# A change to a kernel

A Trainium2 kernel in Tile for eight cores. Each change is traced through the code before it is run; then its result is given, and at the end why.

## The inputs

From the reference program:

~~~python
kernel_name = 'mk_seq_postln_d1_jaxref_r4_6d01df'
~~~

The reference program's inputs, by name, type and shape, before any split over the cores:

~~~text
L0_attn_x: bfloat16 [16, 512, 256]
L0_attn_Wq: bfloat16 [256, 256]
L0_attn_bq: bfloat16 [256]
L0_attn_Wk: bfloat16 [256, 256]
L0_attn_bk: bfloat16 [256]
L0_attn_Wv: bfloat16 [256, 256]
L0_attn_bv: bfloat16 [256]
L0_attn_Wo: bfloat16 [256, 256]
L0_attn_bo: bfloat16 [256]
L0_ffn_wqkv: bfloat16 [2, 256, 1536]
L0_ffn_q_scale: bfloat16 [2, 64]
L0_ffn_k_scale: bfloat16 [2, 64]
L0_ffn_wo: bfloat16 [2, 512, 256]
L0_ffn_ln_g: bfloat16 [2, 256]
L0_ffn_ln_b: bfloat16 [2, 256]
L0_ffn_w1: bfloat16 [2, 256, 1364]
L0_ffn_b1: bfloat16 [2, 1364]
L0_ffn_w2: bfloat16 [2, 682, 256]
L0_ffn_b2: bfloat16 [2, 256]
~~~

## The kernel

This version passes the check below.

~~~python
import math
import numpy as np
import ml_dtypes
import concourse.bass as bass
from concourse import mybir
BF = mybir.dt.bfloat16
F32 = mybir.dt.float32
ACT = mybir.ActivationFunctionType
ALU = mybir.AluOpType
AX = mybir.AxisListType
EXPSET = "natural_log_exp_and_others"
def input_shard_spec():
    return {"L0_attn_x": (("core_a", "core_b", "hbm"), None, None)}
def _rope_tables():
    half = np.arange(0, 64, 2, dtype=np.float32)
    inv = 1.0 / 10000.0 ** (half / 64)
    t = np.arange(512, dtype=np.float32)
    fr = t[None, :] * inv[:, None]
    base = (half + 0.4 * 64) / (1.4 * 64)
    power = (t - 256) / 64.0
    sc = base[:, None] ** power[None, :]
    tabs = [np.cos(fr) * sc, np.sin(fr) * sc, np.cos(fr) / sc, np.sin(fr) / sc]
    full = np.stack([np.tile(a, (4, 1)) for a in tabs], axis=1)
    return np.ascontiguousarray(full.astype(ml_dtypes.bfloat16))
def _mats():
    eye = np.eye(128, dtype=np.float32)
    cen = np.eye(256, dtype=np.float32) - 1.0 / 256
    cen = cen.reshape(2, 128, 256).transpose(1, 0, 2).reshape(128, 512)
    one = np.full((128, 128), 1.0 / 256, np.float32)
    blk = np.kron(np.eye(4, dtype=np.float32), np.ones((32, 32), np.float32))
    neg = np.where(np.arange(128)[None, :] < np.arange(128)[:, None], -1e4, 0.0).astype(np.float32)
    return np.ascontiguousarray(np.concatenate([eye, cen, one, blk, neg], axis=1).astype(ml_dtypes.bfloat16))
def kernel(tc, ins, outs):
    nc = tc.nc
    out = outs[0]
    NS = mybir.DependencyInfo(mybir.DependencyClass.NoSync, mybir.DependencyReason.DATA)
    MT = [(m * 128, min(128, 682 - m * 128)) for m in range(6)]
    def after(inst, prevs):
        for p in prevs:
            tc.add_manual_dep(inst.ins, p.ins.name, NS, reason="order")
        return inst
    with tc.sbuf_pool(name="const", bufs=1) as cp, tc.psum_pool(name="ps", bufs=1) as ps, \
            tc.sbuf_pool(name="rot", bufs=2) as rp:
        def sc_tile(shape=(128, 2, 512), dt=F32):
            return ps.tile(list(shape), dt, tag="sc", bufs=2, name="sc")
        def mm_tile(shape=(128, 512), dt=F32):
            return ps.tile(list(shape), dt, tag="mm", bufs=4, name="mm")
        def b10(name):
            return rp.tile([128, 2, 512], BF, name=name, tag="b10", bufs=5)
        def f5(name):
            return rp.tile([128, 512], F32, name=name, tag="f5", bufs=3)
        def b5(name):
            return rp.tile([128, 512], BF, name=name, tag="b5", bufs=4)
        def big(shape, name):
            return rp.tile(shape, BF, name=name, tag="E", bufs=6)
        def ot_tile(shape, name):
            return rp.tile(shape, BF, name=name, tag="ot", bufs=4)
        xn = cp.tile([128, 8, 256], BF, name="xn")
        xsrc = ins["L0_attn_x"][:, :, :].rearrange("b (k p) e -> p (b k) e", p=128)
        mats = cp.tile([128, 1024], BF, name="mats")
        msrc = nc.inline_tensor(_mats(), name="matsc")
        wnat = ot_tile([128, 4, 2, 256], "wnat")
        pA = cp.tile([16, 128], BF, name="pA")
        pB = cp.tile([48, 128], BF, name="pB")
        bvr = cp.tile([1, 256], BF, name="bvr")
        nc.vector.memset(pA[:], 0.0)
        nc.vector.memset(pB[:], 0.0)
        def wsrc4(nm):
            return ins["L0_attn_" + nm][:, :].rearrange("(t p) e -> p t e", p=128)
        nc.sync.dma_start(out=xn[:, 0:2], in_=xsrc[:, 0:2])
        nc.scalar.dma_start(out=mats[:, 0:128], in_=msrc[:, 0:128])
        nc.scalar.dma_start(out=xn[:, 2:4], in_=xsrc[:, 2:4])
        nc.sync.dma_start(out=wnat[:, 0], in_=wsrc4("Wq"))
        nc.scalar.dma_start(out=wnat[:, 1], in_=wsrc4("Wk"))
        for j, nm in enumerate(["bq", "bk"]):
            [nc.sync, nc.scalar][j].dma_start(
                out=pA[4 * j:4 * j + 4].rearrange("g (i r) -> g i r", r=32)[:, :, 0:16],
                in_=ins["L0_attn_" + nm][:].rearrange("(g i d) -> g i d", g=4, i=4))
        nc.sync.dma_start(out=wnat[:, 2], in_=wsrc4("Wv"))
        nc.scalar.dma_start(out=pA[8:10], in_=ins["L0_attn_bo"][:].rearrange("(t p) -> t p", p=128))
        nc.sync.dma_start(out=bvr[:], in_=ins["L0_attn_bv"][:].rearrange("(o n) -> o n", o=1))
        nc.scalar.dma_start(out=wnat[:, 3], in_=wsrc4("Wo"))
        nc.sync.dma_start(out=xn[:, 4:8], in_=xsrc[:, 4:8])
        nc.scalar.dma_start(out=mats[:, 128:1024], in_=msrc[:, 128:1024])
        for j, nm in enumerate(["q_scale", "k_scale"]):
            nc.sync.dma_start(
                out=pB[4 * j:4 * j + 4].rearrange("q (i r) -> q i r", r=32),
                in_=ins["L0_ffn_" + nm][:, :].flatten().rearrange("(q r) -> q r", r=32).unsqueeze(1)
                .to_broadcast([4, 4, 32]))
        for r0, nm in ((8, "b2"), (12, "ln_g"), (16, "ln_b")):
            nc.sync.dma_start(out=pB[r0:r0 + 4],
                              in_=ins["L0_ffn_" + nm][:, :].flatten().rearrange("(q p) -> q p", p=128))
        for l in range(2):
            for hf in range(2):
                r0 = 20 + l * 12 + hf * 6
                nc.sync.dma_start(out=pB[r0:r0 + 5],
                                  in_=ins["L0_ffn_b1"][l, hf * 682:hf * 682 + 640].rearrange("(m p) -> m p", p=128))
                nc.sync.dma_start(out=pB[r0 + 5:r0 + 6, 0:42],
                                  in_=ins["L0_ffn_b1"][l, hf * 682 + 640:hf * 682 + 682].rearrange("(o n) -> o n", o=1))
        rope = big([128, 4, 512], "rope")
        nc.sync.dma_start(out=rope[:], in_=nc.inline_tensor(_rope_tables(), name="ropec")[:, :, :])
        wv2 = cp.tile([128, 2, 2, 512], BF, name="wv2")
        wqk = cp.tile([128, 2, 2, 4, 2, 4, 32], BF, name="wqk")
        wo2 = cp.tile([128, 2, 4, 256], BF, name="wo2")
        w1 = cp.tile([128, 2, 2, 1364], BF, name="w1")
        w2 = cp.tile([128, 2, 6, 256], BF, name="w2")
        ident = mats[:, 0:128]
        cen = mats[:, 128:640].rearrange("p (t e) -> p t e", t=2)
        ones = mats[:, 640:768]
        blk = mats[:, 768:896]
        neg = mats[:, 896:1024].unsqueeze(1).to_broadcast([128, 2, 128])
        one_r = cp.tile([1, 128], BF, name="one_r")
        nc.vector.memset(one_r[:], 1.0)
        nc.scalar.preload_act_table_set(EXPSET)
        x0 = cp.tile([128, 2, 2, 512], BF, name="x0")
        def load_xT(b):
            for t in range(2):
                pt = mm_tile(dt=BF)
                for k in range(4):
                    nc.tensor.transpose(pt[:, k * 128:(k + 1) * 128], xn[:, b * 4 + k, t * 128:(t + 1) * 128], ident)
                nc.vector.tensor_copy(x0[:, t, b], pt[:])
        wT = rp.tile([128, 2, 2, 4, 4, 32], BF, name="wT", tag="hid", bufs=2)
        nc.gpsimd.memset(wT[:, 0], 0.0)
        nc.gpsimd.memset(wT[:, 1], 0.0)
        wvT = cp.tile([128, 2, 256], BF, name="wvT")
        woP = b10("woP")
        woPv = woP[:].rearrange("p t (g i d) -> p t g i d", g=4, i=4)
        woT = cp.tile([128, 4, 256], BF, name="woT")
        def w_T(j):
            for et in range(2):
                pt = mm_tile((128, 256), BF)
                for ot in range(2):
                    nc.tensor.transpose(pt[:, ot * 128:(ot + 1) * 128], wnat[:, j, ot, et * 128:(et + 1) * 128], ident)
                if j < 2:
                    nc.vector.tensor_copy(wT[:, j, et, :, :, 0:16], pt[:].rearrange("p (g i d) -> p g i d", g=4, i=4))
                else:
                    nc.vector.tensor_copy(wvT[:, et], pt[:])
        load_xT(0)
        w_T(0)
        w_T(1)
        colA = cp.tile([128, 16], F32, name="colA")
        colAb = cp.tile([128, 16], BF, name="colAb")
        pt = mm_tile((128, 16), BF)
        nc.tensor.transpose(pt[:, 0:16], pA[:], ident[0:16, 0:16])
        nc.vector.tensor_copy(colA[:], pt[:])
        x1 = cp.tile([128, 2, 2, 514], BF, name="x1")
        xa = cp.tile([128, 2, 2, 514], BF, name="xa")
        x2 = cp.tile([128, 2, 2, 514], BF, name="x2")
        def rstd_of(sq, b_eps=1e-5):
            v = mm_tile()
            for t in range(2):
                nc.tensor.matmul(v[:], lhsT=ones, rhs=sq[:, t], start=t == 0, stop=t == 1)
            ve = f5("ve")
            nc.vector.tensor_scalar(ve[:], v[:], b_eps, None, ALU.add)
            lv = f5("lv")
            nc.scalar.activation(lv[:], ve[:], ACT.Ln)
            r = b5("rstd")
            nc.scalar.activation(r[:], lv[:], ACT.Exp, scale=-0.5)
            return r
        def projA(b):
            qk = []
            vv = rp.tile([128, 4, 16, 32], BF, name="vv", tag="v", bufs=3)
            nc.gpsimd.memset(vv[:], 0.0)
            for g in range(4):
                t = rp.tile([128, 2, 512], BF, name="qk", tag="q", bufs=8)
                for j in range(2):
                    p = mm_tile()
                    for et in range(2):
                        nc.tensor.matmul(p[:], lhsT=wT[:, j, et, g].rearrange("p i d -> p (i d)"),
                                         rhs=x0[:, et, b], start=et == 0, stop=et == 1)
                    nc.vector.tensor_scalar(t[:, j], p[:], colA[:, j * 4 + g:j * 4 + g + 1], None, ALU.add)
                qk.append(t)
            if b == 0:
                w_T(2)
            for k in range(4):
                p = mm_tile((128, 256))
                for et in range(2):
                    nc.tensor.matmul(p[:], lhsT=x0[:, et, b, k * 128:(k + 1) * 128], rhs=wvT[:, et],
                                     start=et == 0, stop=False)
                nc.tensor.matmul(p[:], lhsT=one_r[:, 0:128], rhs=bvr[:], start=False, stop=True)
                nc.vector.tensor_copy(vv[:, k, :, 0:16], p[:].rearrange("p (h d) -> p h d", d=16))
            return qk, vv
        def attnA(qk, vv):
            oT = ot_tile([128, 4, 512], "oT")
            for qh in range(2):
                qsl = slice(qh * 256, qh * 256 + 256)
                es = []
                for k in range(4):
                    e = big([128, 2, 2, 2, 2, 256], "E")
                    ef = e[:].rearrange("p a v u g q -> p (a v u g) q")
                    for a in range(2):
                        for v in range(2):
                            s = sc_tile((128, 2, 2, 256))
                            for g2 in range(2):
                                for u in range(2):
                                    i = 2 * v + u
                                    g = 2 * a + g2
                                    pp = slice(32 * i, 32 * i + 32)
                                    nc.tensor.matmul(s[:, u, g2], lhsT=qk[g][pp, 1, k * 128:(k + 1) * 128],
                                                     rhs=qk[g][pp, 0, qsl], start=True, stop=True)
                            nc.scalar.activation(e[:, a, v].rearrange("p u g q -> p (u g q)"),
                                                 s[:].rearrange("p u g q -> p (u g q)"), ACT.Exp, scale=0.25)
                    z = mm_tile((128, 256))
                    for h in range(16):
                        nc.tensor.matmul(z[:], lhsT=ident, rhs=ef[:, h], start=h == 0, stop=h == 15)
                    lz = rp.tile([128, 256], F32, name="lz", tag="lz", bufs=2)
                    nc.scalar.activation(lz[:], z[:], ACT.Ln)
                    r = rp.tile([128, 256], BF, name="rz", tag="rz", bufs=2)
                    nc.scalar.activation(r[:], lz[:], ACT.Exp, scale=-1.0)
                    for hh in range(2):
                        sl = slice(hh * 8, hh * 8 + 8)
                        nc.vector.tensor_tensor(ef[:, sl], ef[:, sl], r[:].unsqueeze(1).to_broadcast([128, 8, 256]),
                                                ALU.mult)
                    es.append(e)
                for gp in range(2):
                    o = mm_tile((128, 2, 256))
                    for g2 in range(2):
                        g = gp * 2 + g2
                        for k in range(4):
                            for i in range(4):
                                nc.tensor.matmul(o[32 * i:32 * i + 32, g2], lhsT=vv[:, k, g * 4 + i],
                                                 rhs=es[k][:, gp, i // 2, i % 2, g2], start=k == 0, stop=k == 3)
                    nc.vector.tensor_copy(oT[:, gp * 2:gp * 2 + 2, qsl], o[:])
            return oT
        def postA(b, oT):
            y = sc_tile()
            for t in range(2):
                ts = slice(t * 128, t * 128 + 128)
                for g in range(4):
                    nc.tensor.matmul(y[:, t], lhsT=woT[:, g, ts], rhs=oT[:, g], start=g == 0, stop=False)
                for ek in range(2):
                    nc.tensor.matmul(y[:, t], lhsT=cen[:, ek, ts], rhs=x0[:, ek, b], start=False, stop=ek == 1)
            xc = b10("xc")
            sq = b10("sq")
            for t in range(2):
                nc.vector.tensor_scalar(xc[:, t], y[:, t], cbo[:, t:t + 1], None, ALU.add)
            nc.scalar.activation(sq[:], xc[:], ACT.Square)
            r = rstd_of(sq)
            nc.vector.tensor_tensor(x1[:, :, b, 2:514], xc[:], r[:].unsqueeze(1).to_broadcast([128, 2, 512]),
                                    ALU.mult)
        pj0 = projA(0)
        load_xT(1)
        for t in (x1, xa, x2):
            nc.gpsimd.memset(t[:, :, :, 0:2], 0.0)
        nc.gpsimd.memset(woP[:], 0.0)
        nc.gpsimd.tensor_copy(woPv[:, :, :, :, 0:16], wnat[:, 3].rearrange("p t (g i d) -> p t g i d", g=4, i=4))
        for l in range(2):
            wsrc = ins["L0_ffn_wqkv"][l].rearrange("(t p) n -> p t n", p=128)
            for et in range(2):
                wst = b10("wst")
                nc.sync.dma_start(out=wst[:].rearrange("p a b -> p (a b)"), in_=wsrc[:, et, 0:1024])
                src = wst[:].rearrange("p a (s i f r) -> p (a s) i f r", s=2, i=4, f=2)
                for hf in range(2):
                    nc.gpsimd.tensor_copy(wqk[:, l, et, :, hf], src[:, :, :, hf])
            nc.sync.dma_start(out=wv2[:, l], in_=wsrc[:, :, 1024:1536])
            nc.sync.dma_start(out=wo2[:, l], in_=ins["L0_ffn_wo"][l].rearrange("(t p) n -> p t n", p=128))
            nc.sync.dma_start(out=w1[:, l], in_=ins["L0_ffn_w1"][l].rearrange("(t p) n -> p t n", p=128))
            nc.sync.dma_start(out=w2[:, l, 0:5], in_=ins["L0_ffn_w2"][l, 0:640].rearrange("(t p) n -> p t n", p=128))
            nc.sync.dma_start(out=w2[0:42, l, 5], in_=ins["L0_ffn_w2"][l, 640:682])
        cbo = cp.tile([128, 2], F32, name="cbo")
        colB = cp.tile([128, 48], F32, name="colB")
        colBb = cp.tile([128, 48], BF, name="colBb")
        crow = cp.tile([1, 256], BF, name="crow")
        tabs = cp.tile([128, 2, 2, 2, 2, 512], BF, name="tabs")
        b1c = cp.tile([128, 2, 12], F32, name="b1c")
        w2m = cp.tile([128, 6], F32, name="w2m")
        def prepA():
            nc.vector.tensor_copy(colAb[:], colA[:])
            p = mm_tile((128, 2))
            for t in range(2):
                for ek in range(2):
                    nc.tensor.matmul(p[:, t:t + 1], lhsT=cen[:, ek, t * 128:t * 128 + 128], rhs=colAb[:, 8 + ek:9 + ek],
                                     start=ek == 0, stop=ek == 1)
            nc.vector.tensor_copy(cbo[:], p[:])
            for g in range(4):
                p = mm_tile((128, 256))
                for t in range(2):
                    nc.tensor.matmul(p[:], lhsT=woPv[:, t, g].rearrange("p i d -> p (i d)"), rhs=cen[:, t],
                                     start=t == 0, stop=t == 1)
                nc.vector.tensor_copy(woT[:, g], p[:])
        def prepB():
            p = mm_tile((128, 48), BF)
            nc.tensor.transpose(p[:, 0:48], pB[:], ident[0:48, 0:48])
            nc.vector.tensor_copy(colB[:], p[:])
            nc.vector.tensor_copy(colBb[:], p[:])
            for l in range(2):
                for j in range(2):
                    for hf in range(2):
                        s_own = colB[:, j * 4 + l * 2 + hf:j * 4 + l * 2 + hf + 1]
                        s_oth = colB[:, j * 4 + l * 2 + 1 - hf:j * 4 + l * 2 + 2 - hf]
                        nc.vector.tensor_scalar(tabs[:, l, j, 0, hf], rope[:, 2 * j], s_own, None, ALU.mult)
                        nc.vector.tensor_scalar(tabs[:, l, j, 1, hf], rope[:, 2 * j + 1], s_oth,
                                                -1.0 if hf == 0 else 1.0, ALU.mult, ALU.mult)
        def prepF(l):
            bp = mm_tile((128, 12))
            for hf in range(2):
                for m, (m0, mn) in enumerate(MT):
                    c0 = hf * 682 + m0
                    for t in range(2):
                        nc.tensor.matmul(bp[0:mn, hf * 6 + m:hf * 6 + m + 1], lhsT=w1[:, l, t, c0:c0 + mn],
                                         rhs=colBb[:, 16 + l * 2 + t:17 + l * 2 + t], start=t == 0, stop=t == 1)
            for hf in range(2):
                a, c = hf * 6, 20 + l * 12 + hf * 6
                nc.vector.tensor_tensor(b1c[:, l, a:a + 5], bp[:, a:a + 5], colB[:, c:c + 5], ALU.add)
                nc.vector.tensor_tensor(b1c[0:42, l, a + 5:a + 6], bp[0:42, a + 5:a + 6], colB[0:42, c + 5:c + 6],
                                        ALU.add)
            for t in range(2):
                nc.vector.tensor_scalar(w1[:, l, t], w1[:, l, t], colB[:, 12 + l * 2 + t:13 + l * 2 + t], None,
                                        ALU.mult)
        def prepL():
            p = mm_tile((128, 256))
            for t in range(2):
                nc.tensor.matmul(p[0:1], lhsT=colBb[:, 10 + t:11 + t], rhs=cen[:, t], start=t == 0, stop=t == 1)
            nc.vector.tensor_copy(crow[:], p[0:1])
            for n, ks in ((128, slice(0, 5)), (42, slice(5, 6))):
                nc.vector.tensor_reduce(out=w2m[0:n, ks], in_=w2[0:n, 1, ks], axis=AX.X, op=ALU.add)
                nc.vector.tensor_scalar(w2m[0:n, ks], w2m[0:n, ks], 1.0 / 256, None, ALU.mult)
            for k in range(6):
                n = MT[k][1]
                nc.vector.tensor_scalar(w2[0:n, 1, k], w2[0:n, 1, k], w2m[0:n, k:k + 1], None, ALU.subtract)
        def hview(xt, ek, b, a=0, n=512):
            s = 2 if ek == 0 else 1
            return xt[:, ek, b, s + a:s + a + n]
        def qkrot(l, xt, b):
            res = {}
            for g in range(2):
                for j in range(2):
                    p = sc_tile()
                    for hf in range(2):
                        for et in range(2):
                            nc.tensor.matmul(p[:, hf], lhsT=wqk[:, l, et, 2 * j + g, hf].rearrange("p i r -> p (i r)"),
                                             rhs=hview(xt, et, b), start=et == 0, stop=et == 1)
                    sq = b10("sqq")
                    nc.scalar.activation(sq[:], p[:], ACT.Square)
                    ss = mm_tile()
                    for hf in range(2):
                        nc.tensor.matmul(ss[:], lhsT=blk, rhs=sq[:, hf], start=hf == 0, stop=hf == 1)
                    lv = f5("lvq")
                    nc.scalar.activation(lv[:], ss[:], ACT.Ln, scale=65536.0)
                    iv = b5("ivq")
                    nc.scalar.activation(iv[:], lv[:], ACT.Exp, scale=-0.5)
                    qn = b10("qn")
                    for hf in range(2):
                        nc.vector.scalar_tensor_tensor(qn[:, hf], iv[:], 1e12 / 256.0, p[:, hf], ALU.min, ALU.mult)
                    pa = b10("pa")
                    pb = b10("pb")
                    nc.vector.tensor_tensor(pa[:], qn[:], tabs[:, l, j, 0], ALU.mult)
                    for hf in range(2):
                        nc.vector.tensor_tensor(pb[:, hf], qn[:, 1 - hf], tabs[:, l, j, 1, hf], ALU.mult)
                    q = rp.tile([128, 2, 512], BF, tag="q", bufs=8, name="q")
                    nc.vector.tensor_tensor(q[:], pa[:], pb[:], ALU.add)
                    res[(g, j)] = q
            return res
        def vproj(l, xt, b):
            vt = rp.tile([128, 4, 8, 65], BF, name="vt", tag="v", bufs=3)
            nc.gpsimd.memset(vt[:, :, :, 64:65], 1.0)
            for k in range(4):
                p = mm_tile()
                for et in range(2):
                    nc.tensor.matmul(p[:], lhsT=hview(xt, et, b, k * 128, 128), rhs=wv2[:, l, et],
                                     start=et == 0, stop=et == 1)
                nc.scalar.activation(vt[:, k, :, 0:64], p[:].rearrange("p (h d) -> p h d", d=64), ACT.Copy)
            return vt
        def attnB(qs, vt):
            ot = ot_tile([128, 4, 512], "ot")
            for g in range(2):
                e = big([128, 4, 4, 256], "eB")
                for kp in range(2):
                    for ip in range(2):
                        s = sc_tile()
                        for i2 in range(2):
                            sv = s[:, i2].rearrange("p (k q) -> p k q", k=2)[:, :, 0:128]
                            nc.tensor.matmul(sv, lhsT=ident, rhs=neg, start=True, stop=False,
                                             skip_group_check=True)
                        for kk in range(2):
                            kb = kp * 2 + kk
                            w = 256 if kb < 3 else 128
                            for hf in range(2):
                                for i2 in range(2):
                                    pp = slice(32 * (ip * 2 + i2), 32 * (ip * 2 + i2) + 32)
                                    nc.tensor.matmul(s[:, i2, kk * 256:kk * 256 + w],
                                                     lhsT=qs[(g, 1)][pp, hf, kb * 128:kb * 128 + 128],
                                                     rhs=qs[(g, 0)][pp, hf, kb * 128:kb * 128 + w],
                                                     start=False, stop=kk == 1 and hf == 1,
                                                     skip_group_check=True)
                        n = 512 if kp == 0 else 384
                        ev = e[:, ip * 2:ip * 2 + 2, kp * 2:kp * 2 + 2].rearrange("p i k q -> p i (k q)")[:, :, 0:n]
                        nc.scalar.activation(ev, s[:, :, 0:n], ACT.Exp, scale=8.0 * 65536.0)
                for i in range(4):
                    nc.gpsimd.affine_select(out=e[:, i, 0:3, 128:256], in_=e[:, i, 0:3, 128:256],
                                            pattern=[[0, 3], [-1, 128]], compare_op=ALU.is_ge, fill=0.0, base=0,
                                            channel_multiplier=1)
                for w in range(4):
                    o = mm_tile((128, 4, 65))
                    for i in range(4):
                        h = g * 4 + i
                        nc.tensor.matmul(o[:, i], lhsT=e[:, i, w, 0:128], rhs=vt[:, w, h],
                                         start=True, stop=w == 0)
                        if w > 0:
                            nc.tensor.matmul(o[:, i], lhsT=e[:, i, w - 1, 128:256], rhs=vt[:, w - 1, h],
                                             start=False, stop=True)
                    r = rp.tile([128, 4], F32, name="rb", tag="rb", bufs=4)
                    nc.vector.reciprocal(r[:], o[:, :, 64])
                    nc.vector.tensor_tensor(
                        ot[:, w, g * 256:(g + 1) * 256].rearrange("p (i d) -> p i d", d=64), o[:, :, 0:64],
                        r[:].unsqueeze(2).to_broadcast([128, 4, 64]), ALU.mult)
            return ot
        def woB(l, b, ot, xt, xo):
            oTb = ot_tile([128, 4, 512], "oTb")
            for c in range(4):
                pt = mm_tile(dt=BF)
                for w in range(4):
                    nc.tensor.transpose(pt[:, w * 128:(w + 1) * 128], ot[:, w, c * 128:(c + 1) * 128], ident)
                nc.vector.tensor_copy(oTb[:, c], pt[:])
            for t in range(2):
                ts = slice(t * 128, t * 128 + 128)
                y = mm_tile()
                for c in range(4):
                    nc.tensor.matmul(y[:], lhsT=wo2[:, l, c, ts], rhs=oTb[:, c], start=c == 0, stop=c == 3)
                nc.vector.tensor_tensor(xo[:, t, b, 2:514], y[:], xt[:, t, b, 2:514], ALU.add)
        def lnB(b, xi):
            hc = sc_tile()
            for t in range(2):
                for ek in range(2):
                    nc.tensor.matmul(hc[:, t], lhsT=cen[:, ek, t * 128:t * 128 + 128], rhs=hview(xi, ek, b),
                                     start=ek == 0, stop=ek == 1)
            sq = b10("sq")
            nc.scalar.activation(sq[:], hc[:], ACT.Square)
            r = rstd_of(sq)
            hn = rp.tile([128, 2, 512], BF, tag="hn", bufs=2, name="hn")
            nc.vector.tensor_tensor(hn[:], hc[:], r[:].unsqueeze(1).to_broadcast([128, 2, 512]), ALU.mult)
            return hn
        def w1mm(l, hn, c0, mn):
            p = mm_tile()
            for t in range(2):
                nc.tensor.matmul(p[0:mn], lhsT=w1[:, l, t, c0:c0 + mn], rhs=hn[:, t], start=t == 0, stop=t == 1)
            return p
        def ffn1(l, b, hn):
            hid = rp.tile([128, 6, 512], BF, tag="hid", bufs=2, name="hid")
            nc.vector.memset(hid[:, 5], 0.0)
            for m, (m0, mn) in enumerate(MT):
                p = w1mm(l, hn, 682 + m0, mn)
                if m % 2:
                    nc.vector.tensor_scalar(hid[0:mn, m], p[0:mn], b1c[0:mn, l, 6 + m:7 + m], None, ALU.add)
                else:
                    nc.scalar.activation(hid[0:mn, m], p[0:mn], ACT.Identity, bias=b1c[0:mn, l, 6 + m:7 + m])
            with tc.high_priority():
                gi = nc.scalar.activation(hid[:], hid[:], ACT.Gelu)
                after(nc.scalar.preload_act_table_set(EXPSET), [gi])
            for m, (m0, mn) in enumerate(MT):
                p = w1mm(l, hn, m0, mn)
                nc.vector.scalar_tensor_tensor(hid[0:mn, m], p[0:mn], b1c[0:mn, l, m:m + 1], hid[0:mn, m],
                                               ALU.add, ALU.mult)
            return hid
        def ffn2(b, hid, xi, xo):
            for t in range(2):
                ts = slice(t * 128, t * 128 + 128)
                y = mm_tile()
                for m, (m0, mn) in enumerate(MT):
                    nc.tensor.matmul(y[:], lhsT=w2[0:mn, 0, m, ts], rhs=hid[0:mn, m], start=m == 0, stop=m == 5)
                nc.vector.scalar_tensor_tensor(xo[:, t, b, 2:514], y[:], colB[:, 8 + t:9 + t], xi[:, t, b, 2:514],
                                               ALU.add, ALU.add)
        def attn(l, b, xt, xo):
            qs = qkrot(l, xt, b)
            vt = vproj(l, xt, b)
            ot = attnB(qs, vt)
            woB(l, b, ot, xt, xo)
        fin = xn
        dst = out[:, :, :].rearrange("(c b) (k p) e -> p c (b k) e", c=8, p=128)
        def last(b, hid):
            for kp in range(2):
                ys = []
                mv = rp.tile([128, 2, 2], F32, name="mv")
                for k2 in range(2):
                    k = kp * 2 + k2
                    y = mm_tile((128, 256))
                    ys.append(y)
                    tsl = slice(k * 128, k * 128 + 128)
                    for m, (m0, mn) in enumerate(MT):
                        nc.tensor.matmul(y[:], lhsT=hid[0:mn, m, tsl], rhs=w2[0:mn, 1, m], start=m == 0, stop=False)
                    for t in range(2):
                        nc.tensor.matmul(y[:], lhsT=xa[:, t, b, 2 + k * 128:130 + k * 128], rhs=cen[:, t],
                                         start=False, stop=False)
                        nc.tensor.matmul(y[:], lhsT=x1[:, t, b, 2 + k * 128:130 + k * 128], rhs=cen[:, t],
                                         start=False, stop=False)
                    nc.tensor.matmul(y[:], lhsT=one_r[:, 0:128], rhs=crow[:], start=False, stop=True)
                    st = rp.tile([128, 6], F32, name="st")
                    nc.vector.bn_stats(out=st[:], in_=y[:])
                    nc.vector.bn_aggr(out=mv[:, k2], in_=st[:])
                ve = rp.tile([128, 2], F32, name="vef")
                nc.vector.tensor_scalar(ve[:], mv[:, :, 1], 1e-5, None, ALU.add)
                lv = rp.tile([128, 2], F32, name="lvf")
                nc.scalar.activation(lv[:], ve[:], ACT.Ln)
                rs = rp.tile([128, 2], F32, name="rsf")
                nc.scalar.activation(rs[:], lv[:], ACT.Exp, scale=-0.5)
                for k2 in range(2):
                    nc.vector.tensor_scalar(fin[:, b * 4 + kp * 2 + k2], ys[k2][:], mv[:, k2, 0:1], rs[:, k2:k2 + 1],
                                            ALU.subtract, ALU.mult)
        def sends(pieces):
            ev = [big([128, 8, 512], "ev") for _ in pieces]
            with tc.collective(replica_groups=[list(range(8))], shared_outs=[e[:] for e in ev],
                               sems=len(pieces)) as cc:
                for i, s in enumerate(pieces):
                    inc = cc.remote_dma_broadcast_einops(
                        ev[i][:], fin[:, 2 * s:2 * s + 2].rearrange("p k e -> p (k e)"), remote_sem=cc.sems[i],
                        repeat="R p f -> S p R f")
                    cc.wait_inc(cc.sems[i], inc, acquire=[ev[i][:]])
            for i, s in enumerate(pieces):
                for k in range(2):
                    [nc.sync, nc.scalar][k].dma_start(
                        out=dst[:, :, 2 * s + k], in_=ev[i][:].rearrange("p c (k e) -> p c k e", k=2)[:, :, k])
        prepA()
        oT = attnA(*pj0)
        pj1 = projA(1)
        postA(0, oT)
        prepB()
        oT = attnA(*pj1)
        attn(0, 0, x1, xa)
        prepF(0)
        hid = ffn1(0, 0, lnB(0, xa))
        ffn2(0, hid, xa, x2)
        postA(1, oT)
        attn(0, 1, x1, xa)
        prepF(1)
        prepL()
        hid = ffn1(0, 1, lnB(1, xa))
        ffn2(1, hid, xa, x2)
        attn(1, 0, x2, xa)
        hid = ffn1(1, 0, lnB(0, xa))
        last(0, hid)
        sends([0, 1])
        attn(1, 1, x2, xa)
        hid = ffn1(1, 1, lnB(1, xa))
        last(1, hid)
        sends([2, 3])
~~~

## The check

Each version is built for the chip and then run in the instruction-level simulator with its race detector on. The run must end, and the outputs must be finite and agree with the reference within bounds. A version can fail by a data race, a semaphore race, a deadlock, NaN or inf, wrong values, a read of memory that it has not written, or a refusal by the build. The simulator fills memory that was never written with NaN and refuses most reads of bytes that still belong to an earlier tile. Tile gives a tile its slot at its first write; tiles of one tag take their slots in the order in which the code first writes them, while other ready work may be reordered; a deadlock over slots is found when the kernel is built. The race detector takes semaphore waits and drains, with what follows from them, as order. Queue order serves between TensorE's matmuls and transposes, except in the row-tile case below; on another engine it does not order a compute instruction's write after an earlier compute instruction's read, whatever the distance. It also counts as data races, when nothing orders them, two engines on one PSUM bank and 32-partition quadrant, reads included; two matmuls from different row tiles of one tiling mode into one bank and quadrant; and two Pool instructions in which different Q7 cores both read or both write the same 16 partitions, the cores being counted from each operand's start partition. A wait on an engine's compute instruction covers its earlier compute instructions. Most reads of SBUF or PSUM bytes last written under another tensor's name are refused, padding included.

## Change 1, to the kernel above

~~~diff
--- before.py
+++ after.py
@@ -112,13 +112,13 @@
         one_r = cp.tile([1, 128], BF, name="one_r")
         nc.vector.memset(one_r[:], 1.0)
         nc.scalar.preload_act_table_set(EXPSET)
-        x0 = cp.tile([128, 2, 2, 512], BF, name="x0")
+        x0 = [cp.tile([128, 2, 512], BF, name=f"x0_{_}") for _ in range(2)]
         def load_xT(b):
             for t in range(2):
                 pt = mm_tile(dt=BF)
                 for k in range(4):
                     nc.tensor.transpose(pt[:, k * 128:(k + 1) * 128], xn[:, b * 4 + k, t * 128:(t + 1) * 128], ident)
-                nc.vector.tensor_copy(x0[:, t, b], pt[:])
+                nc.vector.tensor_copy(x0[b][:, t], pt[:])
         wT = rp.tile([128, 2, 2, 4, 4, 32], BF, name="wT", tag="hid", bufs=2)
         nc.gpsimd.memset(wT[:, 0], 0.0)
         nc.gpsimd.memset(wT[:, 1], 0.0)
@@ -143,9 +143,9 @@
         pt = mm_tile((128, 16), BF)
         nc.tensor.transpose(pt[:, 0:16], pA[:], ident[0:16, 0:16])
         nc.vector.tensor_copy(colA[:], pt[:])
-        x1 = cp.tile([128, 2, 2, 514], BF, name="x1")
-        xa = cp.tile([128, 2, 2, 514], BF, name="xa")
-        x2 = cp.tile([128, 2, 2, 514], BF, name="x2")
+        x1 = [cp.tile([128, 2, 514], BF, name=f"x1_{_}") for _ in range(2)]
+        xa = [cp.tile([128, 2, 514], BF, name=f"xa_{_}") for _ in range(2)]
+        x2 = [cp.tile([128, 2, 514], BF, name=f"x2_{_}") for _ in range(2)]
         def rstd_of(sq, b_eps=1e-5):
             v = mm_tile()
             for t in range(2):
@@ -167,7 +167,7 @@
                     p = mm_tile()
                     for et in range(2):
                         nc.tensor.matmul(p[:], lhsT=wT[:, j, et, g].rearrange("p i d -> p (i d)"),
-                                         rhs=x0[:, et, b], start=et == 0, stop=et == 1)
+                                         rhs=x0[b][:, et], start=et == 0, stop=et == 1)
                     nc.vector.tensor_scalar(t[:, j], p[:], colA[:, j * 4 + g:j * 4 + g + 1], None, ALU.add)
                 qk.append(t)
             if b == 0:
@@ -175,7 +175,7 @@
             for k in range(4):
                 p = mm_tile((128, 256))
                 for et in range(2):
-                    nc.tensor.matmul(p[:], lhsT=x0[:, et, b, k * 128:(k + 1) * 128], rhs=wvT[:, et],
+                    nc.tensor.matmul(p[:], lhsT=x0[b][:, et, k * 128:(k + 1) * 128], rhs=wvT[:, et],
                                      start=et == 0, stop=False)
                 nc.tensor.matmul(p[:], lhsT=one_r[:, 0:128], rhs=bvr[:], start=False, stop=True)
                 nc.vector.tensor_copy(vv[:, k, :, 0:16], p[:].rearrange("p (h d) -> p h d", d=16))
@@ -229,19 +229,19 @@
                 for g in range(4):
                     nc.tensor.matmul(y[:, t], lhsT=woT[:, g, ts], rhs=oT[:, g], start=g == 0, stop=False)
                 for ek in range(2):
-                    nc.tensor.matmul(y[:, t], lhsT=cen[:, ek, ts], rhs=x0[:, ek, b], start=False, stop=ek == 1)
+                    nc.tensor.matmul(y[:, t], lhsT=cen[:, ek, ts], rhs=x0[b][:, ek], start=False, stop=ek == 1)
             xc = b10("xc")
             sq = b10("sq")
             for t in range(2):
                 nc.vector.tensor_scalar(xc[:, t], y[:, t], cbo[:, t:t + 1], None, ALU.add)
             nc.scalar.activation(sq[:], xc[:], ACT.Square)
             r = rstd_of(sq)
-            nc.vector.tensor_tensor(x1[:, :, b, 2:514], xc[:], r[:].unsqueeze(1).to_broadcast([128, 2, 512]),
+            nc.vector.tensor_tensor(x1[b][:, :, 2:514], xc[:], r[:].unsqueeze(1).to_broadcast([128, 2, 512]),
                                     ALU.mult)
         pj0 = projA(0)
         load_xT(1)
-        for t in (x1, xa, x2):
-            nc.gpsimd.memset(t[:, :, :, 0:2], 0.0)
+        for t in x1 + xa + x2:
+            nc.gpsimd.memset(t[:, :, 0:2], 0.0)
         nc.gpsimd.memset(woP[:], 0.0)
         nc.gpsimd.tensor_copy(woPv[:, :, :, :, 0:16], wnat[:, 3].rearrange("p t (g i d) -> p t g i d", g=4, i=4))
         for l in range(2):
@@ -320,7 +320,7 @@
                 nc.vector.tensor_scalar(w2[0:n, 1, k], w2[0:n, 1, k], w2m[0:n, k:k + 1], None, ALU.subtract)
         def hview(xt, ek, b, a=0, n=512):
             s = 2 if ek == 0 else 1
-            return xt[:, ek, b, s + a:s + a + n]
+            return xt[b][:, ek, s + a:s + a + n]
         def qkrot(l, xt, b):
             res = {}
             for g in range(2):
@@ -417,7 +417,7 @@
                 y = mm_tile()
                 for c in range(4):
                     nc.tensor.matmul(y[:], lhsT=wo2[:, l, c, ts], rhs=oTb[:, c], start=c == 0, stop=c == 3)
-                nc.vector.tensor_tensor(xo[:, t, b, 2:514], y[:], xt[:, t, b, 2:514], ALU.add)
+                nc.vector.tensor_tensor(xo[b][:, t, 2:514], y[:], xt[b][:, t, 2:514], ALU.add)
         def lnB(b, xi):
             hc = sc_tile()
             for t in range(2):
@@ -458,7 +458,7 @@
                 y = mm_tile()
                 for m, (m0, mn) in enumerate(MT):
                     nc.tensor.matmul(y[:], lhsT=w2[0:mn, 0, m, ts], rhs=hid[0:mn, m], start=m == 0, stop=m == 5)
-                nc.vector.scalar_tensor_tensor(xo[:, t, b, 2:514], y[:], colB[:, 8 + t:9 + t], xi[:, t, b, 2:514],
+                nc.vector.scalar_tensor_tensor(xo[b][:, t, 2:514], y[:], colB[:, 8 + t:9 + t], xi[b][:, t, 2:514],
                                                ALU.add, ALU.add)
         def attn(l, b, xt, xo):
             qs = qkrot(l, xt, b)
@@ -479,9 +479,9 @@
                     for m, (m0, mn) in enumerate(MT):
                         nc.tensor.matmul(y[:], lhsT=hid[0:mn, m, tsl], rhs=w2[0:mn, 1, m], start=m == 0, stop=False)
                     for t in range(2):
-                        nc.tensor.matmul(y[:], lhsT=xa[:, t, b, 2 + k * 128:130 + k * 128], rhs=cen[:, t],
+                        nc.tensor.matmul(y[:], lhsT=xa[b][:, t, 2 + k * 128:130 + k * 128], rhs=cen[:, t],
                                          start=False, stop=False)
-                        nc.tensor.matmul(y[:], lhsT=x1[:, t, b, 2 + k * 128:130 + k * 128], rhs=cen[:, t],
+                        nc.tensor.matmul(y[:], lhsT=x1[b][:, t, 2 + k * 128:130 + k * 128], rhs=cen[:, t],
                                          start=False, stop=False)
                     nc.tensor.matmul(y[:], lhsT=one_r[:, 0:128], rhs=crow[:], start=False, stop=True)
                     st = rp.tile([128, 6], F32, name="st")
~~~

### Trace

1. Hunks in order.
 - `x0` goes from one `[128, 2, 2, 512]` tile to a list of two `[128, 2, 512]` tiles `x0_0`, `x0_1`; `load_xT` writes `x0[b][:, t]`.
 - `x1`, `xa`, `x2` go from `[128, 2, 2, 514]` each to lists of two `[128, 2, 514]` tiles, six names in pool `const` (bufs=1).
 - `projA` reads `x0[b][:, et]` and `x0[b][:, et, k*128:...]`.
 - `postA` reads `x0[b][:, ek]` and writes `x1[b][:, :, 2:514]`.
 - The pad memsets loop over `x1 + xa + x2`, six Pool instructions on `t[:, :, 0:2]` in place of three.
 - `hview` returns `xt[b][:, ek, s+a:s+a+n]`.
 - `woB`, `ffn2` and `last` index by `[b]` first. No PSUM tile, semaphore or `rot` tag changes.

2. Index order. The old axes were (partition, t, b, column); the new form is tile b, then (partition, t, column). Taking each site: `x0[:, t, b]` becomes `x0[b][:, t]`; `x1[:, :, b, 2:514]` becomes `x1[b][:, :, 2:514]`, shape [128, 2, 512], matching `xc[:]` and the broadcast `r`. `xa[:, t, b, 2 + k*128:130 + k*128]` becomes `xa[b][:, t, 2 + k*128:130 + k*128]`; for k=3 that is 386:514, and the row has 514 columns. Every replacement names the same logical element.

3. Is any use left in the old form, slicing a list? Callers: `attn(0, 0, x1, xa)` hands lists to `qkrot`, `vproj` and `woB`; the first two touch them only through `hview(xt, et, b)`, and `woB` uses `xo[b]` and `xt[b]`. `lnB(0, xa)` uses `hview(xi, ek, b)`. `ffn2(0, hid, xa, x2)` uses `xo[b]`, `xi[b]`. `last` reads `xa[b]`, `x1[b]`. `attnA`, `attnB`, `ffn1`, `sends` do not name these tensors. No old four-index use remains.

4. Could the lists share one slot? The const pool has bufs=1, so two tiles of one tag, both live, would block. The names are `f"x0_{_}"` with `_` being 0 and 1, likewise for the other three, so eight different names and no explicit tag. That is the same naming form by which `colA`, `cbo` and the rest get their own slots.

5. Who writes each byte before its first read? `hview` with ek=1 starts at s=1: first trip columns 1..512 of half 1; with ek=0 columns 2..513 of half 0. Columns 2..513 of `x1[b]` come from `postA(b)`, of `xa[b]` from `woB` in two writes (t=0, 1), of `x2[b]` from `ffn2` likewise. Column 1 comes from `nc.gpsimd.memset(t[:, :, 0:2], 0.0)`, which covers both halves of all six tiles. For `vproj` at k=3, ek=1: start 1+384=385, end 513, inside the row. The single-column shift crosses no tile edge. Nothing unwritten is read.

6. Does the pad memset read stray names? In `for t in x1 + xa + x2`, list concatenation gives six tiles; `t` is a kernel-scope variable, and the functions with their own `t` loop bind it locally. `load_xT(1)` runs before it and binds its own. Harmless.

7. Pool neighbours. The six memsets stand after the `vv` memset and before `nc.gpsimd.memset(woP[:], 0.0)`. All start at partition 0 over 128 partitions, so core k takes partitions 16k..16k+15 in each; no two cores meet on the same partitions. Their bytes are disjoint from one another.

8. Ordering of real hazards. `xa[0]` is written in `attn(0, 0)` by VectorE, read by TensorE in `lnB` and VectorE in `ffn2`, then rewritten in `attn(1, 0, x2, xa)`. All accesses are visible to Tile under name `xa_0`, so it draws the read-before-write edges and emits the semaphores. `x1[b]` is written once by `postA` and read to the end in `last`. With batch 1 in another tile, edges between `xa_0` and `xa_1` are not needed, as no bytes are shared. Is anything lost that only the joint tile ordered? The old batches occupied disjoint columns, so no true dependency is dropped.

9. Deadlock over slots. Tags `q` (8), `b10` (5), `E` (6), `ot` (4), `hid` (2), `sc` (2), `mm` (4) keep their users and their order of first writes. Splitting adds no wait between holders of those slots; it can only remove edges. The const tiles are never recycled. No new cycle appears.

10. Operand rules. `x1[b]` rows have step 514 elements; a start at column 1 is 2 bytes past an even word, legal for bf16 under the Trainium skill's SBUF alignment rule, which asks only for a multiple of the element size. Partitions come from dim 0 in full. VectorE pairs all start at partition 0, the same quadrant. Matmul rhs is [128, 512], unit step.

11. Space, since the kernel is large. Bytes per partition, each tile padded to 32. Const before: xn 4096, mats 2048, pA+pB+bvr 1024, wv2 4096, wqk 8192, wo2 4096, w1 10912, w2 6144, one_r 256, x0 4096, wvT 1024, woT 2048, colA 64, colAb 32, x1/xa/x2 3×4128=12384, cbo 32, colB 192, colBb 96, crow 512, tabs 16384, b1c 96, w2m 32: 77856. Rot: b10 10240, f5 6144, b5 4096, E 49152, ot 16384, hid 12288, v 3×4160=12480, q 16384, lz 2048, rz 1024, rb 128, hn 4096, mv/st/vef/lvf/rsf 5×64=320: 134784. Sum 212640.

12. Does the split still fit? 2×514×2 = 2056 pads to 2080; six make 12480, 96 more than 12384. x0 stays 4096. The sum is 212736. The SBUF page gives 224 KiB less 16 KiB of descriptor scratch, about 208 KiB, leaving roughly 100 bytes. Small constants the builder may hold are not printed and would have to exceed that margin while staying within the earlier one, 96 bytes larger, to break this. On the printed tiles it fits.

13. PSUM: `sc` 2×2 banks and `mm` 4×1 bank fill all eight, as before.

14. Weighing. No site has a wrong index, no byte is read early, no hazard loses its edge. The nearest risk is the space margin of roughly 100 bytes, closed by the sum in step 12. The riskiest new access is `hview` reading column 1 of the separate tiles, closed by `nc.gpsimd.memset(t[:, :, 0:2], 0.0)`. The forecast is that the version passes; a refusal for space would be the next most likely outcome.

Verdict before the run: it passes the check (chance of passing: 88 in 100).

### Result

The version passed the check.

## Why change 1 passed

A near version deadlocked:

~~~text
concourse.bass_interp.DeadlockException: Deadlock detected!
Tile x1_189 (needed by I-273, InstMemset from kernel.py::244) is waiting for a slot of tag 'x1' (without tag= or offset=, a tile's tag is its name) of pool 'const' (bufs=1); all of that tag's slots are held by x1_188.
Tile xa_191 (needed by I-275, InstMemset from kernel.py::244) is waiting for a slot of tag 'xa' (without tag= or offset=, a tile's tag is its name) of pool 'const' (bufs=1); all of that tag's slots are held by xa_190.
[cut]
~~~

From that version to this one:

~~~diff
--- before.py
+++ after.py
@@ -113,5 +113,5 @@
         nc.vector.memset(one_r[:], 1.0)
         nc.scalar.preload_act_table_set(EXPSET)
-        x0 = [cp.tile([128, 2, 512], BF, name="x0") for _ in range(2)]
+        x0 = [cp.tile([128, 2, 512], BF, name=f"x0_{_}") for _ in range(2)]
         def load_xT(b):
             for t in range(2):
@@ -144,7 +144,7 @@
         nc.tensor.transpose(pt[:, 0:16], pA[:], ident[0:16, 0:16])
         nc.vector.tensor_copy(colA[:], pt[:])
-        x1 = [cp.tile([128, 2, 514], BF, name="x1") for _ in range(2)]
-        xa = [cp.tile([128, 2, 514], BF, name="xa") for _ in range(2)]
-        x2 = [cp.tile([128, 2, 514], BF, name="x2") for _ in range(2)]
+        x1 = [cp.tile([128, 2, 514], BF, name=f"x1_{_}") for _ in range(2)]
+        xa = [cp.tile([128, 2, 514], BF, name=f"xa_{_}") for _ in range(2)]
+        x2 = [cp.tile([128, 2, 514], BF, name=f"x2_{_}") for _ in range(2)]
         def rstd_of(sq, b_eps=1e-5):
             v = mm_tile()
~~~

The riskiest place is naming. Pool `const` has `bufs=1`, and a tile without `tag=` or `offset=` takes its name as tag, a rule the message states. Two live tiles of one name therefore share one slot. The list comprehensions for `x1`, `xa` and `x2` close this with `name=f"x1_{_}"`, `name=f"xa_{_}"` and `name=f"x2_{_}"`: each tile is the only one of its tag.

The near version wrote `name="x1"` and `name="xa"` inside the same comprehensions. The loop `for t in x1 + xa + x2` first writes the second tile of each list while the first still has its readers ahead. So x1_189, needed by memset I-273, waits for x1_188, and xa_191, needed by I-275, waits for xa_190.

The printed message names the holders but not the whole cycle. Likely it closes so: `last(0, hid)` still reads `x1[0]`, and its `mm` tiles come in code order after those of `attn(0, 1, x1, xa)`, which needs `x1[1]`. The first tile cannot be released before the second is written.

The rest holds because each index moved only from an axis to the list, and the memsets still write column 1 that `hview` reads for `ek` 1. In the kernel before the change one joint tile per name held both batches, so no second tile asked for a slot. The near version gave no program.

On a chip. No chip run of this version is shown, and a pass in the simulator leaves that open.

The trace in hindsight. Step 4 decided it: it asked whether the lists share one slot under `bufs=1` and closed that with the distinct f-string names, exactly what separates this version from the deadlocked one. The recount gives 77856 + 134784 = 212640 bytes before and 212736 after, leaving roughly 100 of about 208 KiB. The pass settles the doubt over space in step 12 for this build, and that over unwritten column 1 in step 5 for the simulator. Only the constants the builder might hold, mentioned in step 12, rested on unseen ground.

To carry over. When one tile is split into a list of tiles in a pool with `bufs=1`, check that each tile that must live beside the others has its own name or tag, or that their tag has enough `bufs=`, since otherwise the second waits for the first one's slot.
